# A change to a kernel

A Trainium2 kernel in raw Bass. Each change is traced through the code before it is run; then its result is given, and at the end why.

## The inputs

From the reference program:

~~~python
kernel_name = 'mk_seq_postln_d1_jaxref_r4_91b065'
~~~

The reference program's inputs, by name, type and shape:

~~~text
L0_attn_hidden_states: float32 [8, 1024, 256]
L0_attn_Wq: float32 [256, 256]
L0_attn_bq: float32 [256]
L0_attn_Wk: float32 [256, 256]
L0_attn_bk: float32 [256]
L0_attn_Wv: float32 [256, 256]
L0_attn_bv: float32 [256]
L0_attn_Wo: float32 [256, 256]
L0_attn_bo: float32 [256]
L0_ffn_ln1_g: float32 [256]
L0_ffn_ln1_b: float32 [256]
L0_ffn_w1: float32 [1024, 256]
L0_ffn_b1: float32 [1024]
L0_ffn_ln2_g: float32 [1024]
L0_ffn_ln2_b: float32 [1024]
L0_ffn_w2: float32 [256, 1024]
L0_ffn_b2: float32 [256]
~~~

## The kernel

This version passes the check below. Parts that the changes do not touch are left out, as marked.

~~~python
from contextlib import ExitStack
import concourse.bass as bass
from concourse import mybir
F32 = mybir.dt.float32
F32R = mybir.dt.float32r
ALU = mybir.AluOpType
ACT = mybir.ActivationFunctionType
AX = mybir.AxisListType
P = 128
ATTN_EPS = 1e-6
LN_EPS = 1e-5
SCALE_FLOOR = 1e-5
class Uses:
    def __init__(self, first, bank, banks):
        self.first, self.bank, self.banks, self.k = first, bank, banks, 0
    def take(self):
        k = self.k
        self.k += 1
        return self.first + k, (self.bank + k) % self.banks
class Half:
    def __init__(self, n, lap=0):
        self.n, self.lap, self.par = n, lap, n % 2
    def at(self, per_half, k=0):
        return per_half * self.n + k + 2 * per_half * self.lap
    def ahead(self, d):
        return Half(self.n + d, self.lap)
def block_kernel(nc, x, Wq, bq, Wk, bk, Wv, bv, Wo, bo, ln1_g, ln1_b, w1, b1, ln2_g, ln2_b, w2, b2, out):
    B, S, E = x.shape
    HID = w1.shape[0]
    HEADS = 16
    HD = E // HEADS
    TOK = 512
    NH = B * S // TOK
    NT = TOK // P
    EC = E // P
    HC = HID // P
# ... lines 37 to 42 left out
    for n in range(NH + 1):
        near, late = n < NH - 2, n >= 1
# ... lines 45 to 49 left out
    def t_uses(h):
        return Uses(T_AT[h.n] + 2 * T_PER * h.lap, T_AT[h.n] % 3, 3)
    def m_uses(h):
        return Uses(M_AT[h.n] + 2 * M_PER * h.lap, M_AT[h.n] % 2, 2)
    def f_uses(h):
        return Uses(F_AT[h.n] + 2 * F_PER * h.lap, F_AT[h.n] % 2, 2)
# ... lines 56 to 59 left out
    out_v = out.rearrange("b s e -> (b s) e").rearrange("(n p t) e -> p n t e", p=P, t=NT)
    with ExitStack() as ctx:
        def sb(name, shape, dt=F32):
            return ctx.enter_context(nc.sbuf_tensor(name, shape, dt))
        def sem(name):
            return ctx.enter_context(nc.semaphore(name))
        T = [ctx.enter_context(nc.psum_tensor(f"T{i}", [P, 512], F32)) for i in range(3)]
        M = [ctx.enter_context(nc.psum_tensor(f"M{i}", [P, 512], F32)) for i in range(2)]
        F = [ctx.enter_context(nc.psum_tensor(f"F{i}", [P, 512], F32)) for i in range(2)]
        state = ctx.enter_context(nc.psum_tensor("state", [P, 512], F32))
        ident = sb("ident", [P, P])
# ... lines 71 to 77 stand in the diff
        wkv_lo = sb("wkv_lo", [P, EC, 2 * E], F32R)
        wo_hi = sb("wo_hi", [P, EC, E], F32R)
        wo_lo = sb("wo_lo", [P, EC, E], F32R)
        w1_t = sb("w1_t", [P, EC, HID], F32R)
        w2_t = sb("w2_t", [P, HC, E], F32R)
        VEC = {"bq": (0, EC), "g1": (EC, EC), "c1": (2 * EC, EC), "b1": (3 * EC, HC),
               "g2": (3 * EC + HC, HC), "c2": (3 * EC + 2 * HC, HC)}
        NV = 3 * EC + 3 * HC
# ... lines 86 to 88 left out
        gc2 = sb("gc2", [P, HC, 2])
        gc2_hi = sb("gc2_hi", [P, HC, 2], F32R)
        gc2_lo = sb("gc2_lo", [P, HC, 2], F32R)
        c1_parts = sb("c1_parts", [P, EC, 2], F32R)
        b1_lo = sb("b1_lo", [P, HC])
# ... lines 94 to 99 left out
        b1_all = sb("b1_all", [P, HC])
# ... lines 101 to 108 left out
        step = sb("step", [P, 2])
        x_in = sb("x_in", [P, 2, NT, E])
        xt_hi = sb("xt_hi", [P, EC, TOK], F32R)
        xt_lo = sb("xt_lo", [P, EC, TOK], F32R)
# ... lines 113 to 121 left out
        attn = sb("attn", [P, NT, E])
        at_hi = sb("at_hi", [P, EC, TOK], F32R)
        at_lo = sb("at_lo", [P, EC, TOK], F32R)
# ... lines 125 to 128 left out
        ht_hi, ht_lo = at_hi, at_lo
# ... lines 130 to 133 left out
        y2 = sb("y2", [P, 2, NT, E])
        st1 = sb("st1", [P, NT, 6])
        mv1 = sb("mv1", [P, NT, 2])
        var1 = sb("var1", [P, 2, NT])
        r1 = sb("r1", [P, 2, NT])
        st2 = sb("st2", [P, NT, 2, 6])
        mv2 = sb("mv2", [P, NT, 2])
        var2 = sb("var2", [P, NT])
        minus_mean2 = sb("minus_mean2", [P, NT])
        r2 = sb("r2", [P, NT])
        r2_step = sb("r2_step", [P, NT])
        shift2 = sb("shift2", [P, NT])
        mean_rows = sb("mean_rows", [P, 2, E])
        st3 = sb("st3", [P, NT, 6])
        mv3 = sb("mv3", [P, NT, 2])
        var3 = sb("var3", [P, NT])
        r3 = sb("r3", [P, NT])
# ... lines 151 to 170 left out
        t_filled, t_drained = sem("t_filled"), sem("t_drained")
        m_filled, m_drained = sem("m_filled"), sem("m_drained")
        f_filled = sem("f_filled")
# ... lines 174 to 183 left out
        a_hi_made = sem("a_hi_made")
        x_bo_made = sem("x_bo_made")
        ln1_step = sem("ln1_step")
        r1_made = sem("r1_made")
        x1_made = sem("x1_made")
        x1_e_made = sem("x1_e_made")
        mean_rows_made = sem("mean_rows_made")
        x1_c_made = sem("x1_c_made")
        z_made = sem("z_made")
        h_hi_made = sem("h_hi_made")
        gelu_made = sem("gelu_made")
        g_hi_made = sem("g_hi_made")
        g_lo_made = sem("g_lo_made")
        ln2_step = sem("ln2_step")
        r2_made = sem("r2_made")
# ... lines 199 to 204 stand in the diff
        def f32(ap):
            return ap.bitcast(F32)
        def load_vectors(eng, vectors):
# ... lines 208 to 212 left out
        def _(sp):
            def load_x(h):
                sp.dma_start(x_in[:, h.par], x_v[:, h.at(1)]).then_inc(x_loaded[h.par], 16)
            def load_w(i, w):
                sp.dma_start(w_raw[i][:, 0:EC, :], w.rearrange("(c p) e -> p c e", p=P)).then_inc(w_loaded[i], 16)
# ... lines 218 to 222 left out
            sp.dma_start(bk_row, bk.rearrange("(a e) -> a e", a=1).to_broadcast([2, E])).then_inc(rows_loaded, 16)
            for dst, v in ((bv_all, bv), (bo_all, bo), (b2_all, b2)):
                sp.dma_start(dst[:], v.rearrange("(a e) -> a e", a=1).to_broadcast([P, E])).then_inc(rows_loaded, 16)
# ... lines 226 to 231 left out
            for n in (0, 1):
                sp.wait_ge(t_filled, X_TURNED[n])
                sp.wait_ge(x_bo_made, n + 1)
                load_x(Half(n + 2))
            def half(h):
                if h.n + 4 < NH:
                    sp.wait_ge(t_filled, T_AT[h.n] + 2 * T_PER * h.lap)
                    sp.wait_ge(x_bo_made, h.at(1, 3))
                    load_x(h.ahead(4))
                if h.n >= 2:
                    store(h.ahead(-2))
            def store(h):
                sp.wait_ge(out_made, h.at(NT, NT))
                sp.dma_start(out_v[:, h.at(1)], y2[:, h.par]).then_inc(out_free[h.par], 16)
            half(Half(0))
            half(Half(1))
# ... lines 248 to 259 stand in the diff
            pool.memset(head_mask[:], 1.0).then_inc(setup_made, 1)
            pool.wait_ge(setup_made, 2)
            pool.affine_select(out=ident[:], in_=ident[:], compare_op=ALU.not_equal, fill=1.0, base=0,
# ... lines 263 to 270 left out
            pool.memset(minus_half[:], -0.5).then_inc(setup_made, 1)
# ... lines 272 to 274 left out
            def rows_plus_bo(h):
                pool.wait_ge(x_loaded[h.par], 16 * (h.n // 2 + 1) + 16 * h.lap)
                pool.tensor_tensor(x_bo[:, h.par], x_in[:, h.par], bo_all[:, None, :].to_broadcast([P, NT, E]),
                                   ALU.add).then_inc(x_bo_made, 1)
            pool.wait_ge(rows_loaded, 64)
            rows_plus_bo(Half(0))
            rows_plus_bo(Half(1))
            def carry_wait():
# ... lines 283 to 289 stand in the diff
                pool.tensor_tensor(shift2[:], minus_mean2[:], r2_step[:], ALU.mult).then_inc(r2_made, 1)
            def take_mean2(h):
                for t in range(NT + 1):
                    if t < NT:
                        pool.wait_ge(r2_made, h.at(3, 3))
                        if t >= 2:
                            pool.wait_ge(x1_c_made, h.at(NT, t - 1))
                        pool.tensor_tensor(mean_rows[:, t % 2], c_all[:], shift2[:, t:t + 1].to_broadcast([P, E]),
                                           ALU.mult).then_inc(mean_rows_made, 1)
                    if t >= 1:
                        pool.wait_ge(mean_rows_made, h.at(NT, t))
                        pool.tensor_tensor(x1_e[:, h.par, t - 1], x1_e[:, h.par, t - 1], mean_rows[:, (t - 1) % 2],
                                           ALU.add).then_inc(x1_c_made, 1)
# ... lines 303 to 309 stand in the diff
                pool.tensor_tensor(shift3[:], mean_r3[:], minus_ones[:], ALU.mult).then_inc(r3_made, 1)
            def make_out(h):
                pool.wait_ge(r3_made, h.at(3, 3))
                for t in range(NT):
                    if t == 0:
# ... lines 315 to 337 stand in the diff
                if h.n == 0:
                    pool.wait_ge(consts_made, 2)
# ... lines 340 to 345 stand in the diff
            half(Half(1))
# ... lines 347 to 361 stand in the diff
                u, bank = tu.take()
                after(pe, t_drained, u - 2)
                for at, src in tiles:
                    mm = pe.transpose(T[bank][:, at * P:at * P + P], src, ident[:])
                mm.then_inc(t_filled, 1)
            def turn_x(h, tu):
                pe.wait_ge(x_loaded[h.par], 16 * (h.n // 2 + 1) + 16 * h.lap)
                for c in range(EC):
                    turn(tu, [(t, x_in[:, h.par, t, c * P:c * P + P]) for t in range(NT)])
            def project_q(h, c, fu):
                _, bank = fu.take()
                if h.n >= 3:
                    pe.wait_ge(gelu_made, h.ahead(-3).at(HC, HC - EC + c + 1))
# ... lines 375 to 382 left out
                mm.then_inc(f_filled, 1)
            def project_kv(t, mu):
                u, bank = mu.take()
                after(pe, m_drained, u - 1)
# ... lines 387 to 392 left out
            def sum_state(h, kv_drained):
                if h.par == 0 and h.n >= 2:
                    pe.wait_ge(kv_made, (h.n // 2) * 2 * EC + 2 * EC * h.lap)
                pe.wait_ge(m_drained, kv_drained)
                for t in range(NT):
                    for c in range(EC):
                        first = h.par == 0 and t == 0
                        last = h.par == 1 and t == NT - 1
                        mm = pe.matmul(state[:, c * AW:c * AW + P + 1], k_sb[:, t, c * P:c * P + P],
                                       v_sb[:, t, c, 0:P + 1], start=first and c == 0, stop=last,
                                       skip_group_check=True)
                if h.par == 1:
                    mm.then_inc(state_summed, 1)
            def attend(h, t, tu):
                if t == 0:
                    pe.wait_ge(kv_made, (h.n // 2 + 1) * 2 * EC + 2 * EC * h.lap)
                    pe.wait_ge(q_made, h.at(EC, EC))
                u, bank = tu.take()
                pe.wait_ge(t_drained, u - 2)
                for c in range(EC):
# ... lines 413 to 419 stand in the diff
                for ec in range(EC):
                    for a, w in ((at_hi, wo_hi), (at_lo, wo_hi), (at_hi, wo_lo)):
                        mm = pe.matmul(M[bank][:, 0:E], a[:, ec, t * P:t * P + P], w[:, ec],
                                       start=(k == 0), stop=(k == 3 * EC - 1))
                        k += 1
                mm.then_inc(m_filled, 1)
            def turn_gelu(h, part, t, tu):
                pe.wait_ge(gelu_made, h.at(HC, part * 4 + 4))
                turn(tu, [(i, g[:, part * 4 + i, t * P:t * P + P]) for i in range(4)])
            def feed_1(h, j, fu):
                _, bank = fu.take()
                if j >= EC:
                    pe.wait_ge(gelu_made, h.at(HC, j - 1))
                elif h.n < NH - 2:
                    pe.wait_ge(q_made, h.ahead(2).at(EC, j + 1))
                else:
                    pe.wait_ge(gelu_made, h.ahead(-1).at(HC, HC - EC + j + 1))
                k = 0
                for ec in range(EC):
                    for part in (ht_hi, ht_lo):
                        mm = pe.matmul(F[bank][:], w1_t[:, ec, j * P:j * P + P], part[:, ec],
                                       start=(k == 0), stop=(k == 2 * EC - 1))
                        k += 1
# ... lines 443 to 451 stand in the diff
                mm.then_inc(m_filled, 1)
            pe.wait_ge(setup_made, 10)
            tu, mu, fu = Uses(0, 0, 3), Uses(0, 0, 2), Uses(0, 0, 2)
            def turn_square(i):
                pe.wait_ge(w_loaded[i], 16)
                turn(tu, [(ec * EC + oc, w_raw[i][:, oc, ec * P:ec * P + P]) for ec in range(EC) for oc in range(EC)])
            w1_q = w1_raw.rearrange("p a (b e) -> p (a b) e", e=E)
            w2_q = w2_raw.rearrange("p (c a) e -> p c (a e)", c=EC)
            def turn_w1(ec, tu):
                for q in range(2):
                    turn(tu, [(i, w1_q[:, 4 * q + i, ec * P:ec * P + P]) for i in range(4)])
            def turn_w2(q, tu):
                turn(tu, [(i * EC + dc, w2_q[:, dc, (2 * q + i) * P:(2 * q + i) * P + P])
# ... lines 465 to 472 left out
            pe.wait_ge(t_drained, u - 2)
            pe.transpose(T[bank][:, 0:NV], vec_rows, ident[0:NV, 0:NV]).then_inc(t_filled, 1)
            pe.wait_ge(t_drained, x_turned)
# ... lines 476 to 482 left out
            pe.wait_ge(t_drained, u - 2)
# ... lines 484 to 488 left out
            pe.wait_ge(t_drained, x_turned)
# ... lines 490 to 501 left out
            pe.wait_ge(t_drained, u - 2)
# ... lines 503 to 509 left out
            def w2_times_rows(tu):
                u, bank = tu.take()
                pe.wait_ge(t_drained, u)
# ... lines 513 to 517 left out
            def spread_rows(tu):
                u, bank = tu.take()
                pe.wait_ge(t_drained, u)
# ... lines 521 to 523 left out
            def half(h):
                tu, mu, fu = t_uses(h), m_uses(h), f_uses(h)
                near, late = h.n < NH - 2, h.n >= 1
                if near:
                    pe.wait_ge(t_drained, tu.first - (NT if late else 0))
# ... lines 529 to 535 left out
                attn_drained = tu.first + tu.k
                if near:
                    project_kv(0, mu)
                pe.wait_ge(t_drained, attn_drained)
                for c in range(EC):
                    turn(tu, [(t, attn[:, t, c * P:c * P + P]) for t in range(NT)])
                a_turned = tu.first + tu.k
# ... lines 543 to 550 left out
                pe.wait_ge(t_drained, a_turned)
# ... lines 552 to 558 left out
                if near:
                    for t in range(2, NT):
                        project_kv(t, mu)
                    kv_drained = mu.first + mu.k
                pe.wait_ge(z_made, h.at(NT, NT))
                for c in range(EC):
                    turn(tu, [(t, z[:, t, c * P:c * P + P]) for t in range(NT)])
                h_turned = tu.first + tu.k
# ... lines 567 to 572 left out
                pe.wait_ge(t_drained, h_turned)
                for j in range(HC):
                    feed_1(h, j, fu)
                    if late and j in FEED_2_AFTER:
                        feed_2(h.ahead(-1), 1 + FEED_2_AFTER.index(j), mu)
                    if h.n == 0 and j == 1:
                        spread_rows(tu)
                    if j == 2 and h.n < NH - 3:
                        turn_x(h.ahead(3), tu)
                    if j >= 4:
                        turn_gelu(h, 0, j - 4, tu)
            half(Half(0))
            half(Half(1))
# ... lines 586 to 599 stand in the diff
                for c in range(EC):
                    u, bank = tu.take()
                    act.wait_ge(t_filled, u + 1)
                    act.activation(dst[:, c], T[bank][:], ACT.Identity,
                                   scale=1.0 if scale is None else vcol(scale, c)).then_inc(sem_made, 1)
            def exps_q(h, c, fu):
                u, bank = fu.take()
                act.wait_ge(f_filled, u + 1)
                after(act, q_made, h.ahead(-1).at(EC, c + 1))
                act.activation(exp_q[:, c], F[bank][:], ACT.Relu, scale=-1.0,
                               bias=minus_bq[:, c:c + 1]).then_inc(relu_q_made, 1)
                act.wait_ge(relu_q_made, h.at(EC, c + 1))
                act.activation(exp_q[:, c], exp_q[:, c], ACT.Exp, scale=-1.0).then_inc(exp_q_made, 1)
            def keys_values(h, t, mu):
                u, bank = mu.take()
                act.wait_ge(m_filled, u + 1)
                act.activation(v_sb[:, t, :, 0:P], M[bank][:, E:2 * E].rearrange("p (c m) -> p c m", c=EC),
                               ACT.Identity)
                after(act, m_drained, u - 1)
                act.activation(exp_k[:, t % 2], M[bank][:, 0:E], ACT.Relu, scale=-1.0,
# ... lines 620 to 625 stand in the diff
            tu, mu, fu = Uses(0, 0, 3), Uses(0, 0, 2), Uses(0, 0, 2)
            def weight_hi(dst):
                u, bank = tu.take()
                act.wait_ge(t_filled, u + 1)
                act.activation(dst, T[bank][:].rearrange("p (c e) -> p c e", c=EC),
                               ACT.Identity).then_inc(w_hi_made, 1)
            load_vectors(act, (("bq", bq), ("g1", ln1_g), ("c1", ln1_b)))
# ... lines 633 to 635 left out
            hi_parts(x_hi_made, xt_hi, tu)
# ... lines 637 to 655 left out
            def half(h):
                tu, mu, fu = t_uses(h), m_uses(h), f_uses(h)
                near, late = h.n < NH - 2, h.n >= 1
# ... lines 659 to 662 left out
                if near:
                    exps_q(h.ahead(2), 0, fu)
                    keys_values(h.ahead(2), 0, mu)
                hi_parts(a_hi_made, at_hi, tu)
                for t in range(NT):
                    tu.take()
                if near:
                    keys_values(h.ahead(2), 1, mu)
                    exps_q(h.ahead(2), 1, fu)
# ... lines 672 to 676 left out
                hi_parts(h_hi_made, ht_hi, tu, scale="g1")
                if h.n == 0:
                    for _ in range(2):
# ... lines 680 to 691 stand in the diff
                        hi_parts(x_hi_made, xt_hi, tu)
                make_g_hi(h, HC - 1)
                if h.n < NH - 3:
                    act.activation(table[:, 1:2], ones[:, 0:1], ACT.Exp)
            half(Half(0))
            half(Half(1))
# ... lines 698 to 705 stand in the diff
                for c in range(EC):
                    u, bank = tu.take()
                    dve.wait_ge(sem_made, made + c + 1)
                    if scale is None:
                        ins = dve.tensor_tensor(lo[:, c], T[bank][:], f32(hi[:, c]), ALU.subtract)
                    else:
                        ins = dve.scalar_tensor_tensor(lo[:, c], T[bank][:], vcol(scale, c), f32(hi[:, c]),
                                                       ALU.mult, ALU.subtract)
                    ins.then_inc(t_drained, 1)
            def make_q(h, c, fu):
                _, bank = fu.take()
                dve.wait_ge(exp_q_made, h.at(EC, c + 1))
                dve.scalar_tensor_tensor(q_t[:, h.par, c], F[bank][:], bq_plus_1[:, c:c + 1], exp_q[:, c],
                                         ALU.add, ALU.max).then_inc(q_made, 1)
            def make_k(h, t, mu):
                _, bank = mu.take()
                dve.wait_ge(exp_k_made, h.at(NT, t + 1))
                dve.tensor_tensor(k_sb[:, t], exp_k[:, t % 2], M[bank][:, 0:E], ALU.max).then_inc(m_drained, 1)
            def carry_wait():
                dve.memset(unused[:, 3:4], 0.0)
            def make_kv(h):
# ... lines 727 to 731 left out
                for c in range(EC):
                    dve.scalar_tensor_tensor(kv_raw[:, c], bv_all[:, c * P:c * P + P], k_sum[:, c],
                                             state[:, c * AW:c * AW + P], ALU.mult, ALU.add).then_inc(state_step, 1)
                dve.wait_ge(state_step, 3 * done + 3)
                for c in range(EC):
                    dve.tensor_tensor(kv[:, c, 0:P], kv_raw[:, c], head_mask[:].rearrange("p h m -> p (h m)"),
                                      ALU.mult).then_inc(kv_made, 1)
                    dve.tensor_scalar(kv[:, c, P:AW], head_mask[:, :, 0], k_sum[:, c], None,
                                      ALU.mult).then_inc(kv_made, 1)
            def attn_sums(bank):
                return T[bank][:, 0:EC * AW].rearrange("p (c w) -> p c w", c=EC)
            def make_attn(h, tu, pair):
                tiles = [(t, *tu.take()) for t in (pair, pair + 1)]
                for t, u, bank in tiles:
                    dve.wait_ge(t_filled, u + 1)
                    dve.tensor_scalar(den[:, t].rearrange("p (c h) -> p c h", c=EC), attn_sums(bank)[:, :, P:AW],
                                      ATTN_EPS, None, ALU.add).then_inc(attn_step, 1)
                for i, (t, u, bank) in enumerate(tiles):
                    dve.wait_ge(attn_step, h.at(2 * NT, 2 * pair + 1 + i))
                    dve.reciprocal(inv_den[:, t], den[:, t]).then_inc(attn_step, 1)
                for i, (t, u, bank) in enumerate(tiles):
                    dve.wait_ge(attn_step, h.at(2 * NT, 2 * pair + 3 + i))
                    dve.tensor_tensor(attn[:, t].rearrange("p (c h m) -> p c h m", c=EC, h=HB),
                                      attn_sums(bank)[:, :, 0:P].rearrange("p c (h m) -> p c h m", h=HB),
                                      inv_den[:, t].rearrange("p (c h) -> p c h", c=EC)[:, :, :, None]
                                      .to_broadcast([P, EC, HB, HD]), ALU.mult).then_inc(t_drained, 1)
            def gelu_stats(part, t, tu):
                u, bank = tu.take()
                dve.wait_ge(t_filled, u + 1)
                dve.bn_stats(st2[:, t, part], T[bank][:]).then_inc(t_drained, 1)
            def gelu_moments(h, stats_drained):
                dve.wait_ge(t_drained, stats_drained)
                after(dve, r2_made, h.at(3, 0))
                carry_wait()
                for t in range(NT):
                    dve.bn_aggr(mv2[:, t], st2[:, t].rearrange("p a s -> p (a s)")).then_inc(ln2_step, 1)
                dve.wait_ge(ln2_step, h.at(NT + 2, NT))
                dve.tensor_scalar(var2[:], mv2[:, :, 1], LN_EPS, None, ALU.add).then_inc(ln2_step, 1)
                dve.tensor_scalar(minus_mean2[:], mv2[:, :, 0], -1.0, None, ALU.mult).then_inc(ln2_step, 1)
            def make_y1(h, mu):
                dve.wait_ge(x_bo_made, h.at(1, 1))
                after(dve, x1_made, h.at(NT, 0))
                for t in range(NT + 1):
                    if t < NT:
                        u, bank = mu.take()
                        dve.wait_ge(m_filled, u + 1)
                        dve.tensor_tensor(y1[:, t], M[bank][:, 0:E], x_bo[:, h.par, t], ALU.add).then_inc(m_drained, 1)
                    if t >= 1:
                        dve.wait_ge(m_drained, u if t < NT else u + 1)
                        dve.bn_stats(st1[:, t - 1], y1[:, t - 1]).then_inc(ln1_step, 1)
                dve.wait_ge(ln1_step, h.at(2 * NT + 2, NT))
                carry_wait()
                for t in range(NT):
                    dve.bn_aggr(mv1[:, t], st1[:, t]).then_inc(ln1_step, 1)
                dve.wait_ge(ln1_step, h.at(2 * NT + 2, 2 * NT))
                dve.tensor_scalar(var1[:, 0], mv1[:, :, 1], LN_EPS, None, ALU.add).then_inc(ln1_step, 1)
                dve.tensor_scalar(var1[:, 1], mv1[:, :, 1], 1.0 + LN_EPS, LN_EPS * LN_EPS, ALU.mult,
                                  ALU.add).then_inc(ln1_step, 1)
            def make_z(h):
                if h.n < NH - 2:
                    dve.wait_ge(q_made, h.ahead(2).at(EC, EC))
                dve.wait_ge(r1_made, h.at(4, 1))
                for t in range(NT):
                    dve.tensor_scalar(z[:, t], y1[:, t], mv1[:, t, 0:1], r1[:, 1, t:t + 1], ALU.subtract,
                                      ALU.mult).then_inc(z_made, 1)
            def make_y2(h, t, mu):
                u, bank = mu.take()
                if t == 0:
                    dve.wait_ge(out_free[h.par], 16 * (h.n // 2 + 1) + 16 * h.lap)
                dve.wait_ge(m_filled, u + 1)
# ... lines 802 to 811 stand in the diff
                for t in range(NT):
# ... lines 813 to 818 stand in the diff
                                         ALU.subtract).then_inc(g_lo_made, 1)
            steps = [0]
            def done(ins):
# ... lines 822 to 825 left out
            tu, mu, fu = Uses(0, 0, 3), Uses(0, 0, 2), Uses(0, 0, 2)
            def weight_lo(n, hi, lo):
                u, bank = tu.take()
                dve.wait_ge(w_hi_made, n)
                dve.tensor_tensor(lo, T[bank][:].rearrange("p (c e) -> p c e", c=EC), f32(hi),
                                  ALU.subtract).then_inc(t_drained, 1)
# ... lines 832 to 838 left out
            dve.tensor_copy(vec[:], T[bank][:, 0:NV]).then_inc(t_drained, 1)
            dve.wait_ge(t_drained, u + 1)
# ... lines 841 to 879 left out
            dve.tensor_scalar(mean_abs[:], T[bank][:, 0:2], 1.0 / (E * HID), SCALE_FLOOR, ALU.mult,
                              ALU.max).then_inc(t_drained, 1)
            dve.wait_ge(t_drained, u + 1)
# ... lines 883 to 890 left out
            def clip_w1(ec):
                for q in range(2):
                    u, bank = tu.take()
                    dve.wait_ge(t_filled, u + 1)
                    dve.tensor_scalar(w1_t[:, ec, q * 512:q * 512 + 512], T[bank][:], -1.0, None,
                                      ALU.max).then_inc(t_drained, 1)
            def clip_w2(q, tu):
                u, bank = tu.take()
                dve.wait_ge(t_filled, u + 1)
                dve.tensor_scalar(w2_t[:, 2 * q:2 * q + 2], T[bank][:].rearrange("p (i e) -> p i e", i=2), -1.0, None,
                                  ALU.max).then_inc(t_drained, 1)
# ... lines 902 to 918 left out
            for par in (0, 1):
                dve.memset(unused[:, par:par + 1], 0.0).then_inc(out_free[par], 16)
# ... lines 921 to 928 left out
            dve.scalar_tensor_tensor(b1_all[:], products[:, :, 0], step[:, 0:1], b1_lo[:], ALU.mult,
                                     ALU.add).then_inc(t_drained, 1)
            dve.wait_ge(t_drained, u + 1)
# ... lines 932 to 934 left out
            def make_ce_rows(tu):
                u, bank = tu.take()
                dve.wait_ge(t_filled, u + 1)
                dve.tensor_copy(ce_rows[:], T[bank][0:2, 0:E]).then_inc(t_drained, 1)
            def make_ce(tu):
# ... lines 940 to 945 left out
                dve.memset(unused[:, 2:3], 0.0).then_inc(t_drained, 1)
            def half(h):
                tu, mu, fu = t_uses(h), m_uses(h), f_uses(h)
                near, late = h.n < NH - 2, h.n >= 1
# ... lines 950 to 978 left out
                stats_drained = tu.first + tu.k
# ... lines 980 to 982 left out
                if late:
                    gelu_moments(h.ahead(-1), stats_drained)
# ... lines 985 to 988 left out
                for j in range(HC):
                    if late and j == 0:
                        make_y2(h.ahead(-1), 0, mu)
                    if j >= 4:
                        gelu_stats(0, j - 4, tu)
                    make_g_lo(h, j)
                    if h.n == 0 and j == 1:
                        make_ce(tu)
                    if late and j in FEED_2_AFTER:
                        t = 1 + FEED_2_AFTER.index(j)
                        make_y2(h.ahead(-1), t, mu)
                    if j == 2 and h.n < NH - 3:
                        lo_parts(x_hi_made, h.ahead(3).at(EC), xt_hi, xt_lo, tu)
            half(Half(0))
            half(Half(1))
# ... lines 1004 to 1021 stand in the diff
PREP_TERN1 = 17
PREP_TERN2 = 23
PREP_END = 27
X_TURNED = (3, 9)
# ... lines 1026 to 1032 stand in the diff
def kernel(**inputs):
    import numpy as _np
    import concourse.bacc as _bacc
    from concourse import mybir as _mybir
# ... lines 1037 to 1048 left out
~~~

## The check

Each version is built for the chip and then run in the instruction-level simulator with its race detector on. The run must end, and the outputs must be finite and agree with the reference within bounds. A version can fail by a data race, a semaphore race, a deadlock, NaN or inf, wrong values, a read of memory that it has not written, or a refusal by the build. The simulator fills memory that was never written with NaN and refuses most reads of bytes that still belong to an earlier tile. The race detector takes semaphore waits and drains, with what follows from them, as order. Queue order serves between TensorE's matmuls and transposes, except in the row-tile case below; on another engine it does not order a compute instruction's write after an earlier compute instruction's read, whatever the distance. It also counts as data races, when nothing orders them, two engines on one PSUM bank and 32-partition quadrant, reads included; two matmuls from different row tiles of one tiling mode into one bank and quadrant; and two Pool instructions in which different Q7 cores both read or both write the same 16 partitions, the cores being counted from each operand's start partition. A wait on an engine's compute instruction covers its earlier compute instructions. Most reads of SBUF or PSUM bytes last written under another tensor's name are refused, padding included.

## Change 1, to the kernel above

~~~diff
--- before.py
+++ after.py
@@ -71,7 +71,7 @@
         ones = sb("ones", [P, P])
         ones_r = sb("ones_r", [2, P], F32R)
         head_mask = sb("head_mask", [P, HB, HD])
-        minus_half = sb("minus_half", [P, 2 * NT])
+        minus_half = sb("minus_half", [P, NT])
         wq_hi = sb("wq_hi", [P, EC, E], F32R)
         wq_lo = sb("wq_lo", [P, EC, E], F32R)
         wkv_hi = sb("wkv_hi", [P, EC, 2 * E], F32R)
@@ -199,6 +199,7 @@
         ln3_step = sem("ln3_step")
         r3_made = sem("r3_made")
         out_made = sem("out_made")
+        last_out_made = sem("last_out_made")
         out_free = [sem("out_free_0"), sem("out_free_1")]
         def vcol(name, k):
             return vec[:, VEC[name][0] + k:VEC[name][0] + k + 1]
@@ -248,12 +249,17 @@
             with sp.Fori(0, LAPS) as lap:
                 half(Half(2, lap))
                 half(Half(3, lap))
-            for n in TAIL:
+            for n in PEELED:
                 half(Half(n))
+            store(Half(NH - 4))
+            store(Half(NH - 3))
             store(Half(NH - 2))
-            store(Half(NH - 1))
+            last = Half(NH - 1)
+            for t in (0, 2):
+                sp.wait_ge(last_out_made, t + 2)
+                sp.dma_start(out_v[:, last.n, t:t + 2], y2[:, last.par, t:t + 2]).then_inc(out_free[last.par], 16)
             for par in (0, 1):
-                sp.wait_ge(out_free[par], 16 * (NH // 2 + 1))
+                sp.wait_ge(out_free[par], 16 * (NH // 2 + 1 + par))
         @block.gpsimd
         def _(pool):
             pool.memset(ident[:], 0.0).then_inc(setup_made, 1)
@@ -283,7 +289,7 @@
                 pool.tensor_tensor(pool_unused[:], minus_ones[:, 0:1], minus_ones[:, 0:1], ALU.mult)
             def power2(h):
                 pool.wait_ge(ln2_step, h.at(NT + 2, NT + 2))
-                pool.tensor_tensor(r2[:], var2[:], minus_half[:, 0:NT], ALU.pow).then_inc(r2_made, 1)
+                pool.tensor_tensor(r2[:], var2[:], minus_half[:], ALU.pow).then_inc(r2_made, 1)
                 pool.wait_ge(r2_made, h.at(3, 1))
                 pool.tensor_tensor(r2_step[:], r2[:], step[:, 1:2].to_broadcast([P, NT]), ALU.mult).then_inc(r2_made, 1)
                 pool.wait_ge(r2_made, h.at(3, 2))
@@ -303,7 +309,7 @@
             def power3(h):
                 pool.wait_ge(ln3_step, h.at(2 * NT + 1, 2 * NT + 1))
                 after(pool, out_made, h.at(NT))
-                pool.tensor_tensor(r3[:], var3[:], minus_half[:, 0:NT], ALU.pow).then_inc(r3_made, 1)
+                pool.tensor_tensor(r3[:], var3[:], minus_half[:], ALU.pow).then_inc(r3_made, 1)
                 pool.wait_ge(r3_made, h.at(3, 1))
                 pool.tensor_tensor(mean_r3[:], mv3[:, :, 0], r3[:], ALU.mult).then_inc(r3_made, 1)
                 pool.wait_ge(r3_made, h.at(3, 2))
@@ -315,23 +321,15 @@
                         carry_wait()
                     pool.tensor_scalar(y2[:, h.par, t], y2[:, h.par, t], r3[:, t:t + 1], shift3[:, t:t + 1],
                                        ALU.mult, ALU.add).then_inc(out_made, 1)
-            def half(h):
+            def power1(h):
                 pool.wait_ge(ln1_step, h.at(2 * NT + 2, 2 * NT + 2))
-                pool.tensor_tensor(r1[:, 1], var1[:, 1], minus_half[:, 0:NT], ALU.pow).then_inc(r1_made, 1)
-                pool.tensor_tensor(r1[:, 0], var1[:, 0], minus_half[:, 0:NT], ALU.pow).then_inc(r1_made, 1)
+                pool.tensor_tensor(r1[:, 1], var1[:, 1], minus_half[:], ALU.pow).then_inc(r1_made, 1)
+                pool.tensor_tensor(r1[:, 0], var1[:, 0], minus_half[:], ALU.pow).then_inc(r1_made, 1)
                 pool.wait_ge(r1_made, h.at(4, 2))
                 pool.tensor_tensor(mean_r1[:], mv1[:, :, 0], r1[:, 0], ALU.mult).then_inc(r1_made, 1)
                 pool.wait_ge(r1_made, h.at(4, 3))
                 pool.tensor_tensor(shift1[:], mean_r1[:], minus_ones[:], ALU.mult).then_inc(r1_made, 1)
-                pool.wait_ge(r1_made, h.at(4, 4))
-                if h.n >= 1:
-                    power2(h.ahead(-1))
-                    pool.wait_ge(x1_e_made, h.at(1, 0))
-                    take_mean2(h.ahead(-1))
-                if h.n < NH - 2:
-                    rows_plus_bo(h.ahead(2))
-                if h.n >= 2:
-                    power3(h.ahead(-2))
+            def first_rows(h):
                 for t in range(NT):
                     pool.tensor_scalar(x1_e[:, h.par, t], y1[:, t], r1[:, 0, t:t + 1], shift1[:, t:t + 1],
                                        ALU.mult, ALU.add).then_inc(x1_made, 1)
@@ -340,6 +338,17 @@
                 pool.wait_ge(x1_made, h.at(NT, NT))
                 pool.tensor_tensor(x1_e[:, h.par], x1_e[:, h.par], e_all[:, None, :].to_broadcast([P, NT, E]),
                                    ALU.add).then_inc(x1_e_made, 1)
+            def half(h):
+                power1(h)
+                pool.wait_ge(r1_made, h.at(4, 4))
+                if h.n >= 1:
+                    power2(h.ahead(-1))
+                    pool.wait_ge(x1_e_made, h.at(1, 0))
+                    take_mean2(h.ahead(-1))
+                rows_plus_bo(h.ahead(2))
+                if h.n >= 2:
+                    power3(h.ahead(-2))
+                first_rows(h)
                 if h.n >= 2:
                     make_out(h.ahead(-2))
             half(Half(0))
@@ -347,15 +356,30 @@
             with pool.Fori(0, LAPS) as lap:
                 half(Half(2, lap))
                 half(Half(3, lap))
-            for n in TAIL:
+            for n in PEELED:
                 half(Half(n))
-            power3(Half(NH - 2))
-            power2(Half(NH - 1))
+            a, b = Half(NH - 2), Half(NH - 1)
+            pool.wait_ge(x1_e_made, a.n)
+            power2(a.ahead(-1))
+            take_mean2(a.ahead(-1))
+            power1(a)
+            pool.wait_ge(r1_made, a.at(4, 4))
+            power3(a.ahead(-2))
+            first_rows(a)
+            make_out(a.ahead(-2))
+            power3(b.ahead(-2))
+            power1(b)
+            pool.wait_ge(r1_made, b.at(4, 4))
+            power2(a)
+            take_mean2(a)
+            make_out(b.ahead(-2))
+            first_rows(b)
+            power3(a)
+            make_out(a)
             pool.wait_ge(x1_e_made, NH)
-            take_mean2(Half(NH - 1))
-            make_out(Half(NH - 2))
-            power3(Half(NH - 1))
-            make_out(Half(NH - 1))
+            power2(b)
+            take_mean2(b)
+            power3(b)
         @block.tensor
         def _(pe):
             def turn(tu, tiles):
@@ -413,7 +437,7 @@
                     mm = pe.matmul(T[bank][:, c * AW:c * AW + AW], q_t[:, h.par, c, t * P:t * P + P],
                                    kv[:, c], start=True, stop=True)
                 mm.then_inc(t_filled, 1)
-            def project_o(t, mu):
+            def project_o(t, mu, at_hi=at_hi, at_lo=at_lo):
                 u, bank = mu.take()
                 pe.wait_ge(m_drained, u - 1)
                 k = 0
@@ -443,9 +467,12 @@
                 mm.then_inc(f_filled, 1)
             def feed_2(h, t, mu):
                 u, bank = mu.take()
-                pe.wait_ge(g_lo_made, h.at(HC, HC))
+                if h.n < NH - 1:
+                    pe.wait_ge(g_lo_made, h.at(HC, HC))
                 pe.wait_ge(m_drained, u - 1)
                 for j in range(HC):
+                    if h.n == NH - 1:
+                        pe.wait_ge(g_lo_made, h.at(HC, j + 1))
                     for part in (g_hi, g_lo):
                         mm = pe.matmul(M[bank][:, 0:E], part[:, h.par, j, t * P:t * P + P], w2_t[:, j],
                                        start=(j == 0 and part is g_hi), stop=(j == HC - 1 and part is g_lo))
@@ -586,14 +613,67 @@
             with pe.Fori(0, LAPS) as lap:
                 half(Half(2, lap))
                 half(Half(3, lap))
-            for n in TAIL:
+            for n in PEELED:
                 half(Half(n))
-            tu, mu = t_uses(Half(NH)), m_uses(Half(NH))
-            feed_2(Half(NH - 2), NT - 1, mu)
+            a, b = Half(NH - 2), Half(NH - 1)
+            tu, mu, fu = t_uses(a), m_uses(a), f_uses(a)
+            def turn_attn(tu):
+                pe.wait_ge(t_drained, tu.first + tu.k)
+                for c in range(EC):
+                    turn(tu, [(t, attn[:, t, c * P:c * P + P]) for t in range(NT)])
+                return tu.first + tu.k
+            def turn_z(h, tu):
+                pe.wait_ge(z_made, h.at(NT, NT))
+                for c in range(EC):
+                    turn(tu, [(t, z[:, t, c * P:c * P + P]) for t in range(NT)])
+                return tu.first + tu.k
             for t in range(NT):
-                turn_gelu(Half(NH - 1), 1, t, tu)
+                turn_gelu(a.ahead(-1), 1, t, tu)
+            feed_2(a.ahead(-2), NT - 1, mu)
+            attend(a, 0, tu)
+            attend(a, 1, tu)
+            feed_2(a.ahead(-1), 0, mu)
+            attend(a, 2, tu)
+            attend(a, 3, tu)
+            feed_2(a.ahead(-1), 1, mu)
+            a_turned = turn_attn(tu)
+            feed_2(a.ahead(-1), 2, mu)
+            pe.wait_ge(t_drained, a_turned)
             for t in range(NT):
-                feed_2(Half(NH - 1), t, mu)
+                project_o(t, mu)
+            feed_2(a.ahead(-1), 3, mu)
+            attend(b, 0, tu)
+            attend(b, 1, tu)
+            h_turned = turn_z(a, tu)
+            attend(b, 2, tu)
+            attend(b, 3, tu)
+            b_attended = tu.first + tu.k
+            pe.wait_ge(t_drained, h_turned)
+            for j in range(HC):
+                feed_1(a, j, fu)
+                if j == 1:
+                    a_turned = turn_attn(tu)
+                if j == 3:
+                    pe.wait_ge(t_drained, a_turned)
+                    for t in range(NT):
+                        project_o(t, mu, xt_hi, xt_lo)
+                if j >= 4:
+                    turn_gelu(a, 0, j - 4, tu)
+            h_turned = turn_z(b, tu)
+            for t in range(NT):
+                turn_gelu(a, 1, t, tu)
+            feed_2(a, 0, mu)
+            pe.wait_ge(t_drained, h_turned)
+            for j in range(HC):
+                feed_1(b, j, fu)
+                if 1 <= j <= 3:
+                    feed_2(a, j, mu)
+                if j >= 4:
+                    turn_gelu(b, 0, j - 4, tu)
+            for t in range(NT):
+                turn_gelu(b, 1, t, tu)
+            for t in range(NT):
+                feed_2(b, t, mu)
         @block.scalar
         def _(act):
             def hi_parts(sem_made, dst, tu, scale=None):
@@ -620,6 +700,13 @@
                                bias=ones[:, 0:1]).then_inc(relu_k_made, 1)
                 act.wait_ge(relu_k_made, h.at(NT, t + 1))
                 act.activation(exp_k[:, t % 2], exp_k[:, t % 2], ACT.Exp, scale=-1.0).then_inc(exp_k_made, 1)
+            def make_gelu(h, j, fu):
+                u, bank = fu.take()
+                act.wait_ge(f_filled, u + 1)
+                if h.n >= 1 and j % 4 == 0:
+                    act.wait_ge(g_lo_made, h.ahead(-1).at(HC, j + 4))
+                act.activation(g[:, j], F[bank][:], ACT.Gelu, scale=step[:, 0:1],
+                               bias=b1_all[:, j:j + 1]).then_inc(gelu_made, 1)
             def make_g_hi(h, j):
                 act.wait_ge(gelu_made, h.at(HC, j + 1))
                 act.activation(g_hi[:, h.par, j], g[:, j], ACT.Identity, scale=vcol("g2", j)).then_inc(g_hi_made, 1)
@@ -680,12 +767,7 @@
                         tu.take()
                 act.activation(table[:, 0:1], ones[:, 0:1], ACT.Gelu)
                 for j in range(HC):
-                    u, bank = fu.take()
-                    act.wait_ge(f_filled, u + 1)
-                    if late and j % 4 == 0:
-                        act.wait_ge(g_lo_made, h.ahead(-1).at(HC, j + 4))
-                    act.activation(g[:, j], F[bank][:], ACT.Gelu, scale=step[:, 0:1],
-                                   bias=b1_all[:, j:j + 1]).then_inc(gelu_made, 1)
+                    make_gelu(h, j, fu)
                     if j >= 1:
                         make_g_hi(h, j - 1)
                     if j == 3 and h.n < NH - 3:
@@ -698,8 +780,32 @@
             with act.Fori(0, LAPS) as lap:
                 half(Half(2, lap))
                 half(Half(3, lap))
-            for n in TAIL:
+            for n in PEELED:
                 half(Half(n))
+            a, b = Half(NH - 2), Half(NH - 1)
+            tu, fu = t_uses(a), f_uses(a)
+            def skip(n):
+                for _ in range(n):
+                    tu.take()
+            skip(2 * NT)
+            hi_parts(a_hi_made, at_hi, tu)
+            skip(2)
+            hi_parts(h_hi_made, ht_hi, tu, scale="g1")
+            skip(2)
+            for j in range(HC):
+                make_gelu(a, j, fu)
+                if j >= 1:
+                    make_g_hi(a, j - 1)
+                if j == 1:
+                    hi_parts(a_hi_made, xt_hi, tu)
+            make_g_hi(a, HC - 1)
+            skip(NT)
+            hi_parts(h_hi_made, ht_hi, tu, scale="g1")
+            for j in range(HC):
+                make_gelu(b, j, fu)
+                if j >= 1:
+                    make_g_hi(b, j - 1)
+            make_g_hi(b, HC - 1)
         @block.vector
         def _(dve):
             def lo_parts(sem_made, made, hi, lo, tu, scale=None):
@@ -802,10 +908,9 @@
                 dve.wait_ge(x1_c_made, h.at(NT, t + 1))
                 dve.scalar_tensor_tensor(y2[:, h.par, t], M[bank][:, 0:E], r2_step[:, t:t + 1], x1_e[:, h.par, t],
                                          ALU.mult, ALU.add).then_inc(m_drained, 1)
-            def y2_moments(h, drained):
-                dve.wait_ge(m_drained, drained)
-                for t in range(NT):
-                    dve.bn_stats(st3[:, t], y2[:, h.par, t]).then_inc(ln3_step, 1)
+            def y2_stats(h, t):
+                dve.bn_stats(st3[:, t], y2[:, h.par, t]).then_inc(ln3_step, 1)
+            def y2_variance(h):
                 after(dve, r3_made, h.at(3, 0))
                 dve.wait_ge(ln3_step, h.at(2 * NT + 1, NT))
                 carry_wait()
@@ -813,6 +918,11 @@
                     dve.bn_aggr(mv3[:, t], st3[:, t]).then_inc(ln3_step, 1)
                 dve.wait_ge(ln3_step, h.at(2 * NT + 1, 2 * NT))
                 dve.tensor_scalar(var3[:], mv3[:, :, 1], LN_EPS, None, ALU.add).then_inc(ln3_step, 1)
+            def y2_moments(h, drained):
+                dve.wait_ge(m_drained, drained)
+                for t in range(NT):
+                    y2_stats(h, t)
+                y2_variance(h)
             def make_g_lo(h, j):
                 dve.wait_ge(g_hi_made, h.at(HC, j + 1))
                 dve.scalar_tensor_tensor(g_lo[:, h.par, j], g[:, j], vcol("g2", j), f32(g_hi[:, h.par, j]), ALU.mult,
@@ -1004,18 +1114,64 @@
             with dve.Fori(0, LAPS) as lap:
                 half(Half(2, lap))
                 half(Half(3, lap))
-            for n in TAIL:
+            for n in PEELED:
                 half(Half(n))
-            last = Half(NH - 1)
-            tu, mu = t_uses(Half(NH)), m_uses(Half(NH))
-            make_y2(Half(NH - 2), NT - 1, mu)
-            y2_moments(Half(NH - 2), mu.first + mu.k)
+            a, b = Half(NH - 2), Half(NH - 1)
+            tu, mu = t_uses(a), m_uses(a)
             for t in range(NT):
                 gelu_stats(1, t, tu)
-            gelu_moments(last, tu.first + tu.k)
+            gelu_moments(a.ahead(-1), tu.first + tu.k)
+            make_y2(a.ahead(-2), NT - 1, mu)
+            make_attn(a, tu, 0)
+            make_attn(a, tu, 2)
+            make_y2(a.ahead(-1), 0, mu)
+            lo_parts(a_hi_made, a.at(EC), at_hi, at_lo, tu)
+            make_y2(a.ahead(-1), 1, mu)
+            make_y2(a.ahead(-1), 2, mu)
+            make_y1(a, mu)
+            make_attn(b, tu, 0)
+            make_z(a)
+            make_y2(a.ahead(-1), 3, mu)
+            lo_parts(h_hi_made, a.at(EC), ht_hi, ht_lo, tu, scale="g1")
+            make_attn(b, tu, 2)
+            y2_moments(a.ahead(-2), mu.first + mu.k)
+            for j in range(HC):
+                if j == 2:
+                    lo_parts(a_hi_made, b.at(EC), xt_hi, xt_lo, tu)
+                if j == 3:
+                    y2_moments(a.ahead(-1), mu.first + mu.k)
+                if j == 4:
+                    make_y1(b, mu)
+                if j >= 4:
+                    gelu_stats(0, j - 4, tu)
+                make_g_lo(a, j)
+                if j == 5:
+                    make_z(b)
+            lo_parts(h_hi_made, b.at(EC), ht_hi, ht_lo, tu, scale="g1")
             for t in range(NT):
-                make_y2(last, t, mu)
-            y2_moments(last, mu.first + mu.k)
+                gelu_stats(1, t, tu)
+            gelu_moments(a, tu.first + tu.k)
+            for j in range(HC):
+                if 2 <= j <= 5:
+                    make_y2(a, j - 2, mu)
+                if j >= 4:
+                    gelu_stats(0, j - 4, tu)
+                make_g_lo(b, j)
+            y2_moments(a, mu.first + mu.k)
+            for t in range(NT):
+                gelu_stats(1, t, tu)
+            gelu_moments(b, tu.first + tu.k)
+            for t in range(NT):
+                make_y2(b, t, mu)
+                dve.wait_ge(m_drained, mu.first + mu.k)
+                if t == 0:
+                    dve.wait_ge(r3_made, b.at(3, 0))
+                y2_stats(b, t)
+            y2_variance(b)
+            dve.wait_ge(r3_made, b.at(3, 1))
+            for t in range(NT):
+                dve.tensor_scalar(y2[:, b.par, t], y2[:, b.par, t], mv3[:, t, 0:1], r3[:, t:t + 1], ALU.subtract,
+                                  ALU.mult).then_inc(last_out_made, 1)
 PREP_VEC = 5
 PREP_BK = 9
 PREP_ABS = 13
@@ -1026,7 +1182,7 @@
 ROUND = 1.5 * 2 ** 23
 FEED_2_AFTER = (1, 3)
 LAPS = 5
-TAIL = (12, 13, 14, 15)
+PEELED = (12, 13)
 _INS = ['L0_attn_hidden_states', 'L0_attn_Wq', 'L0_attn_bq', 'L0_attn_Wk', 'L0_attn_bk', 'L0_attn_Wv', 'L0_attn_bv',
         'L0_attn_Wo', 'L0_attn_bo', 'L0_ffn_ln1_g', 'L0_ffn_ln1_b', 'L0_ffn_w1', 'L0_ffn_b1', 'L0_ffn_ln2_g',
         'L0_ffn_ln2_b', 'L0_ffn_w2', 'L0_ffn_b2']
~~~

### Trace

1. The hunks in order.
- `minus_half` shrinks to `[P, NT]`; its pow uses drop the slice.
- `last_out_made` is new.
- SP peels only halves 12 and 13, then stores 12, 13 and 14, and stores 15 in two pieces. The final wait becomes `16 * (NH // 2 + 1 + par)`.
- Pool splits `half` into `power1` and `first_rows`, and gets a hand-ordered tail for a=14, b=15. It touches r1, r2, r2_step, shift2, r3, x1_e and y2.
- PE: `project_o` takes its operand buffers, `feed_2` waits per j for half 15, and the tail interleaves a and b over the T, M and F banks.
- ACT gets `make_gelu` and a tail. b's attention hi parts go into xt_hi.
- DVE splits `y2_moments`, gets a tail, and makes the last output itself.
- `PEELED = (12, 13)`.

2. Sizes. `w1_q` and the transposes give EC=2, HC=8, E=256, NT=4, and NH=16 from the old TAIL. `minus_half[:]` is [P,4] against var2 [P,4], so the shapes match. SP's final waits: parity 0 has the initial 16 plus 8 stores = 144 = 16*9. Parity 1 has 16 plus 7 stores plus 2 pieces = 160 = 16*10. Both are reachable.

3. Do the T uses agree?
- PE: gelu 13 part 1 (4), attend a (4), attn a (2), attend b (2), z a (2), attend b (2), attn b (2), gelu a part 0 (4), z b (2), gelu a part 1 (4), gelu b (4+4).
- ACT: skip 8, hi 2, skip 2, hi 2, skip 2, hi 2, skip 4, hi 2.
- DVE: 4, 4, 2, 2, 2, 2, 2, 4, 2, 4, 4, 4.

All three give the same positions. Reuse of a T bank is held by `after(pe, t_drained, u - 2)`.

4. Do the M uses agree? PE: feed_2(12,3), feed_2(13,0..2), project_o a (4), feed_2(13,3), project_o b (4), feed_2 a (4), feed_2 b (4). DVE: make_y2(12,3), make_y2(13,0..2), make_y1(a), make_y2(13,3), make_y1(b), then y2 of a and of b. The assignment matches. F is taken 8+8 times on PE and on ACT.

5. attn is a single buffer. Does `make_attn(b, tu, 0)` overwrite it while a is being turned? It waits `t_filled, u + 1` for attend b, which PE issues after `turn_attn` for a. A wait on an engine's compute instruction covers its earlier compute instructions, so this closes. For y1, `after(dve, x1_made, h.at(NT, 0))` at b waits 60, which is the end of `first_rows(a)`. `make_z(a)` is covered through z_made, PE, ACT and h_hi_made.

6. r2_step has one copy, [P, NT]. Who still reads half 12's values when half 13's are written? DVE's tail begins with `gelu_stats(1, t, tu)`, `gelu_moments(a.ahead(-1), ...)`, and only then `make_y2(a.ahead(-2), NT - 1, mu)`. That last one is half 12, t=3, and reads `r2_step[:, t:t + 1]`, column 3 of half 12.

7. Pool's tail begins with `pool.wait_ge(x1_e_made, a.n)`, which is Pool's own count 14, made at the end of its half 13. Then `power2(a.ahead(-1))` waits `ln2_step, h.at(NT + 2, NT + 2)` = 6*13+6 = 84. The last two increments of `gelu_moments(13)` meet that, and they stand before make_y2(12,3) on DVE. Pool writes r2, waits `r2_made` 40, and writes r2_step.

8. Does another wait hold Pool back? Its waits in `power2` are on ln2_step and r2_made only. Before the change, `half` opened with `pool.wait_ge(ln1_step, h.at(2 * NT + 2, 2 * NT + 2))` ahead of power2. That value comes from `make_y1(h)` on DVE; in the tail it would lie after make_y2(12,3). The tail now calls `power1(a)` after `power2` and `take_mean2`, so that wait comes too late.

9. Does DVE order itself the other way? make_y2(12,3) waits m_filled from feed_2(12,3), whose PE waits are on g_lo_made and m_drained, and `x1_c_made` 4*12+4 = 52. That count is reached by take_mean2(12), before power2(13). Nothing orders Pool's write against DVE's read, in either direction. In time, Pool's small operations can finish while PE still does 16 matmuls, so the read can also take half 13's scale.

10. Is the same hazard present for later halves? `gelu_moments(a)` follows make_y2(13,3), and `gelu_moments(b)` follows make_y2(a,3). Those close; only the first has the inverted order.

11. Does the a loop make progress? PE at j==3 issues feed_1(a,3), then four `project_o` for b, and only then feed_1(a,4). Let b's first M use be u0. project_o(2) has u0+2 and waits `m_drained, u - 1` = u0+1, so project_o(0) must be drained. That is `make_y1(b)`, at DVE j==4.

12. DVE at j==3 first runs `make_g_lo(a, 3)`, waiting g_hi_made for make_g_hi(3). ACT issues make_g_hi(3) at its j==4, after make_gelu(a,4), which waits f_filled of feed_1(a,4). PE issues feed_1(a,4) after project_o(2) and project_o(3). So PE waits for DVE, DVE for ACT and ACT for PE: a closed cycle, on every schedule.

13. Remaining places. Are x-side buffers free for b's attention? For the last projections, project_kv(15) and project_q(15) run in half 13. b's xt_hi is written after a t_filled wait on later PE work, so this closes. The last output waits `r3_made, b.at(3, 1)`. Pool's later power3 operations read r3 and mv3 and write mean_r3 and shift3, not y2.

14. Two faults stand, both free of timing luck. The r2_step pair is unordered, and it is met at the start of the tail, as soon as DVE reads for half 12, t=3. The cycle of step 12 is met later, in the middle of feed_1(a). An on-the-spot race report comes first; if races were reported only after a completed run, the hang would show instead. The forecast is a data race on r2_step between Pool's `power2` for half 13 and DVE's `make_y2` for half 12, with deadlock second.

Verdict before the run: it fails with a data race (chance of passing: 2 in 100).

### Result

The version failed with a data race.

~~~text
RaceCondition: Single-core race (core 0)
WRITE(r2_step) without proper synchronization with prior op READ(r2_step) which is DVE instruction #1216, but this WRITE is only synchronized with DVE instructions through #1215.
Prior Instruction I-5443 : DVE TensorScalarPtr wait:S[x1_c_made]>=52 out=[dt.float32@y2_set+768:[[2048, 128], [1, 256]]] in=[dt.float32@M1_set:[[512, 128], [1, 256]], dt.float32@r2_step_set+3:[[4, 128], [1, 1]], dt.float32@x1_e_set+768:[[2048, 128], [1, 256]]] op0=AluOpType.mult reverse0=False op1=AluOpType.add reverse1=False apply_transpose=False is_tensor_scalar_addr=False is_scalar_tensor_tensor=True is_tensor_tensor_scan=False negate_second_output=False  update:S[m_drained]++1
Current Instruction I-531 :  PL TensorTensor wait:S[r2_made]>=40 out=[dt.float32@r2_step_set:[[4, 128], [1, 4]]] in=[dt.float32@r2_set:[[4, 128], [1, 4]], dt.float32@step_set+1:[[2, 128], [0, 4]]] op=AluOpType.mult  update:S[r2_made]++1
~~~

## Trying a fix

Steps 6 to 9 found it: DVE #1216, waiting `x1_c_made` 52, reads `r2_step`; Pool's I-531, waiting `r2_made` 40, is ordered only through #1215. The half-12 read must precede `gelu_moments` for 13. Step 12's cycle needs `make_y1(b, mu)` before `make_g_lo(a, 3)`.

~~~diff
--- before.py
+++ after.py
@@ -1121,6 +1121,6 @@
             for t in range(NT):
                 gelu_stats(1, t, tu)
+            make_y2(a.ahead(-2), NT - 1, mu)
             gelu_moments(a.ahead(-1), tu.first + tu.k)
-            make_y2(a.ahead(-2), NT - 1, mu)
             make_attn(a, tu, 0)
             make_attn(a, tu, 2)
@@ -1141,5 +1141,4 @@
                 if j == 3:
                     y2_moments(a.ahead(-1), mu.first + mu.k)
-                if j == 4:
                     make_y1(b, mu)
                 if j >= 4:
~~~

Pool's `ln2_step` wait of 84 now covers the half-12 read, which needs only half 12's `x1_c_made` and `feed_2`. At j == 3 `make_y1(b, mu)` drains `project_o` before DVE waits for `g_hi_made`; its `x1_made` 60 needs only earlier DVE work. Order of T and M uses and all counts stay. The risk is a further hazard in the rest of the long tail or behind left-out lines. Chance of passing: 83 in 100.

The patched version passed the check.

The pass confirms both moves together; neither hunk was run alone, so the cycle's cure is backed by the code only, and the patched version was not run on a chip. It cures the fault. Given up: `gelu_moments` for 13 now waits behind `feed_2(12,3)`. The try's "must precede `gelu_moments`" is too strong, since a Pool wait on `m_drained` would also order the pair. Its "needs `make_y1(b, mu)` before `make_g_lo(a, 3)`" is too strong as well, since moving the four `project_o` calls behind `feed_1(a, 4, fu)` would also open the cycle. The printed tail shows no further place to mend.

## Why change 1 failed

The engines are independent, so only waits and drains, with what follows from them, order a write on one after a read on another, and of the incrementing engine's own instructions a wait covers only those up to the increment it counts. That rule comes from the check and the message; the Trainium skill's architecture page also calls unsynchronised access between engines a real hazard.

Before the change, Pool waited on `ln1_step` for half 14 ahead of `power2` for half 13. DVE's former order around the read is not printed.

The cycle has its own rule: a wait must not need work that its own engine, or one waiting on it, issues later. A chip could scale half 12's last tile by half 13's value, and would hang in the cycle; neither was run there.

The trace in hindsight. Steps 6 to 9 decided it, and the 84 recounts from the code.

The cycle in steps 11 and 12 also holds in the code. The race stopped the run first, so the hang was never seen. The result settles step 14's doubt about which is reported first.

To carry over. When a loop's last trips are unrolled and reordered by hand, list for each single-copy buffer the last read of the old value and check that the overwriting engine waits for an increment made by that read or by an instruction ordered after it. A wait dropped or moved behind the write may have been what gave that order. Then follow each bank wait round all engines, to see that no drain stands behind work that the waiting engine issues later.
